# Transformer block: cross attention, sigmoid self attention, quantised convolutional feed-forward

A Trainium2 kernel in raw Bass, and a series of changes to it. Each change is traced through the code, then its result is given.

The kernel runs one transformer block in stages, each with its own SBUF and PSUM tensors from an `ExitStack`, its own semaphores, and one `nc.Block()` that gives each engine a program. In `add_projection`, PE accumulates eight token tiles into two alternating PSUM tensors `y_ps`, and the vector engine adds each one to `xb` and stores it in `x_sb`. The first call of `add_projection` also quantises two feed-forward weights. ACT sums absolute values, PE adds the sums across partitions with a matrix of ones into PSUM tensor `total`, and the vector engine rounds each weight in four pieces. Counting semaphores such as `y_done`, `x_done`, `summed` and `total_done` order the engines inside a block.

## The inputs

The reference program's inputs, by name, type and shape:

~~~text
x: float32 [2, 512, 512]
ctx_768: float32 [2, 8192, 384]
L0_xattn_Wq: float32 [512, 512]
L0_xattn_bq: float32 [512]
L0_xattn_Wk: float32 [512, 384]
L0_xattn_bk: float32 [512]
L0_xattn_Wv: float32 [512, 384]
L0_xattn_bv: float32 [512]
L0_xattn_Wo: float32 [512, 512]
L0_xattn_bo: float32 [512]
L0_attn_w_q: float32 [512, 512]
L0_attn_w_k: float32 [512, 512]
L0_attn_w_v: float32 [512, 512]
L0_attn_g_q: float32 [32]
L0_attn_g_k: float32 [32]
L0_attn_w_o: float32 [512, 512]
L0_attn_b_o: float32 [512]
L0_attn_gamma: float32 [512]
L0_attn_beta: float32 [512]
L0_ffn_w1: float32 [2048, 512]
L0_ffn_conv_w: float32 [2048, 1, 3]
L0_ffn_conv_b: float32 [2048]
L0_ffn_w2: float32 [512, 2048]
~~~

## The kernel

This version passes the check below. Parts that the changes do not touch are left out, as marked.

~~~python
import math
from contextlib import ExitStack
import numpy as np
import concourse.bass as bass
from concourse import mybir
from concourse.alu_op_type import AluOpType as ALU
ACT = mybir.ActivationFunctionType
AX = mybir.AxisListType
F32 = mybir.dt.float32
F32R = mybir.dt.float32r
BF16 = mybir.dt.bfloat16
P = 128
B = 2
T = 512
D = 512
DC = 384
NKV = 8192
NH = 16
HD = D // NH
G = D // P
J = P // HD
KQ = D // P
KC = DC // P
NT = B * T // P
TPS = T // P
CH = 512
TPC = CH // P
NCH = NKV // CH
BG = B * G
PAIRS = J // 2
UNITS = TPC * PAIRS
NHID = 2048
HT = NHID // P
SCALE = 1.0 / math.sqrt(HD)
LN_EPS = 1e-5
ROWS = 3 * HD + 2
class Stage:
    def __init__(self, nc, ctx, tag):
        self.nc, self.ctx, self.tag = nc, ctx, tag
    def sb(self, name, shape, dt=F32):
        return self.ctx.enter_context(self.nc.sbuf_tensor(f"{self.tag}_{name}", shape, dt))
    def ps(self, name, shape, dt=F32):
        return self.ctx.enter_context(self.nc.psum_tensor(f"{self.tag}_{name}", shape, dt))
    def sem(self, name):
        return self.nc.alloc_semaphore(f"{self.tag}_{name}")
# ... lines 46 to 113 left out
            def _(sp):
                sp.dma_start(x_sb[:, :, :], x.rearrange("b (t p) d -> p (b t) d", p=P)).then_inc(x_loaded, 16)
                sp.dma_start(wq[:, :, :], wqT.rearrange("(k p) n -> p k n", p=P)).then_inc(wq_loaded, 16)
                sp.dma_start(bq[:, :], bqT).then_inc(wq_loaded, 16)
                context.load_weights(sp)
                sp.wait_ge(context.w_split, 4)
                for s in range(2):
                    context.load(sp, s, s)
                for n in range(0, BG, 2):
                    for to, part, done in ((qh_d, qh, q_copied), (ql_d, ql, ql_done)):
                        sp.wait_ge(done, n + 2)
                        sp.dma_start(to[:, n:n + 2, :], part[:, n:n + 2, :].bitcast(F32)).then_inc(stored, 16)
                sp.wait_ge(stored, BG * 16)
            @block.gpsimd
            def _(pool):
                make_identity(pool, ident, id_zeroed, id_ready)
                pool.wait_ge(mv_done, NT)
                inverse_root(pool, rstd[:, :], mv[:, :, 1], LN_EPS, half[:, 0:NT], root_step, rstd_done)
                context.clear_queries(pool)
                for s in range(2):
                    context.low_part(pool, s, s)
            @block.vector
            def _(dve):
                dve.wait_ge(x_loaded, 16)
                for t in range(NT):
                    dve.bn_stats(stats[:, t, :], x_sb[:, t, :]).then_inc(stats_done, 1)
                for t in range(NT):
                    dve.wait_ge(stats_done, t + 1)
                    dve.bn_aggr(mv[:, t, :], stats[:, t, :]).then_inc(mv_done, 1)
                dve.wait_ge(rstd_done, 1)
                for t in range(NT):
                    dve.tensor_scalar(xn[:, t, :], x_sb[:, t, :], mv[:, t, 0:1], rstd[:, t:t + 1],
                                      ALU.subtract, ALU.mult).then_inc(xn_done, 1)
                dve.wait_ge(wq_loaded, 32)
                dve.tensor_scalar(bqs[:, :], bq[:, :], SCALE, None, ALU.mult).then_inc(bias_scaled, 1)
                context.split_weights(dve)
                for n in range(BG):
                    dve.wait_ge(q_copied, n + 1)
                    dve.tensor_tensor(ql[:, n, :], qf[:, n, :], qh[:, n, :].bitcast(F32),
                                      ALU.subtract).then_inc(ql_done, 1)
            @block.tensor
            def _(pe):
                pe.wait_ge(id_ready, 1)
                for t in range(NT):
                    pe.wait_ge(xn_done, t + 1)
                    if t >= 2:
                        pe.wait_ge(turned_sb, t - 1)
                    for k in range(KQ):
                        last = pe.transpose(t_ps[t % 2][:, k, :], xn[:, t, k * P:(k + 1) * P], ident[:, :])
                    last.then_inc(turned, 1)
                pe.wait_ge(wq_loaded, 32)
                for n in range(BG):
                    b, g = divmod(n, G)
                    pe.wait_ge(turned_sb, (b + 1) * TPS)
                    if n >= 2:
                        pe.wait_ge(q_copied, n - 1)
                    for k in range(KQ):
                        last = pe.matmul(q_ps[n % 2][:, :], wq[:, k, g * P:(g + 1) * P],
                                         xnT[:, k, b * T:(b + 1) * T], start=(k == 0), stop=(k == KQ - 1))
                    last.then_inc(q_done, 1)
            @block.scalar
            def _(act):
                for t in range(NT):
                    act.wait_ge(turned, t + 1)
                    act.activation(xnT[:, :, t * P:(t + 1) * P], t_ps[t % 2][:, :, :], ACT.Copy).then_inc(turned_sb, 1)
                act.wait_ge(bias_scaled, 1)
                for n in range(BG):
                    if n == BG // 2:
                        for s in range(2):
                            context.high_part(act, 0, s)
                    g = n % G
                    act.wait_ge(q_done, n + 1)
                    act.activation(qf[:, n, :], q_ps[n % 2][:, :], ACT.Identity, bias=bqs[:, g:g + 1], scale=SCALE)
                    act.activation(qh[:, n, :], q_ps[n % 2][:, :], ACT.Identity, bias=bqs[:, g:g + 1],
                                   scale=SCALE).then_inc(q_copied, 1)
def project_context(nc, ident, context, bkT, qh_d, kh_d, kl_d, v_d, shift_h_d, shift_l_d):
    with ExitStack() as ctx:
# ... lines 191 to 218 left out
        NS = TPC * G * PAIRS
        HS = NS // 2
        NB = NH * TPS // 8
        PASSES = ((0, 0), (0, 1), (1, 0))
        NPROD = 2 * G * KC * len(PASSES)
        UNIT = KC * len(PASSES)
# ... lines 225 to 232 left out
        with nc.Block() as block:
# ... lines 234 to 266 left out
            def _(pool):
                def low_keys(c, s, stores):
                    pool.wait_ge(k_stored[s], stores * 32)
                    pool.wait_ge(k_copied, (c + 1) * (2 * G) + 2)
                    pool.tensor_tensor(kl[:, s, :, :], kf[:, s, :, :], kh[:, s, :, :].bitcast(F32),
                                       ALU.subtract).then_inc(kl_done, 1)
                pool.tensor_copy(identb[:, :], ident[:, :]).then_inc(identb_set, 1)
                with pool.Fori(0, B * NCH // 2 - 1) as i:
                    for s in range(2):
                        low_keys(i * 2 + s, s, i)
                        context.low_part(pool, i * 2 + (s + 2), s)
                for s in range(2):
                    low_keys(B * NCH - 2 + s, s, B * NCH // 2 - 1)
# ... lines 280 to 319 left out
            def _(pe):
# ... lines 321 to 352 left out
                for b in range(B):
# ... lines 354 to 375 left out
                    pe.wait_ge(mx_done, (b + 1) * NB)
                    pe.transpose(s_ps[0][:, 0, 0:P], mx[:, :], ident[:, :]).then_inc(row_done, 1)
                    pe.wait_ge(negated, b + 1)
            @block.vector
            def _(dve):
# ... lines 381 to 383 left out
                for b in range(B):
# ... lines 385 to 403 left out
                    dve.wait_ge(shift_stored, b * 32)
                    dve.tensor_scalar(shift[:, :], s_ps[0][0:NH * TPS, 0, 0:P], -1.0, None, ALU.mult).then_inc(negated, 1)
                    dve.wait_ge(negated, b + 1)
                    dve.tensor_copy(shift_h[:, :], shift[:, :]).then_inc(split_h, 1)
# ... lines 408 to 410 left out
def attend(nc, qh_d, ql_d, kh_d, kl_d, v_d, shift_h_d, shift_l_d, ot_d, prefetch=None):
    with ExitStack() as ctx:
        m = Stage(nc, ctx, "a")
        NP = 8
        SLOTS = [u % 3 for u in range(2 * UNITS - 1)] + [1]
        BY_PE = 2 * UNITS - 2
        NU = NCH * UNITS
# ... lines 418 to 438 left out
        PV_CREDIT = NP
        SUM_CREDIT = NP - 1
        FINISH = NP
        SUMS = BY_PE
        def sums(n):
            whole, rest = divmod(n, 2 * UNITS)
            return whole * SUMS + min(rest, BY_PE) + SUM_CREDIT
# ... lines 446 to 458 left out
        with nc.Block() as block:
# ... lines 460 to 499 left out
            def _(pool):
                pool.memset(ones[:, :], 1.0).then_inc(ones_set, 1)
                pool.memset(zeros[:, :].bitcast(F32), 0.0).then_inc(ones_set, 1)
                for s in range(2):
                    pool.wait_ge(ones_set, s + 2)
                    pool.memset(ks[3 * HD:ROWS, s, :, :].bitcast(F32), 1.0).then_inc(ones_set, 1)
                if prefetch:
                    to, source = prefetch
                    pool.wait_ge(s_done, NU)
                    pool.dma_start(to, source.rearrange("(k p) n -> p k n", p=P)).then_inc(prefetched, 16)
                    pool.wait_ge(prefetched, 16)
# ... lines 511 to 592 left out
            def _(act):
# ... lines 594 to 603 left out
                def two_chunks(n, r, half, i, first):
                    for u in range(2 * UNITS):
                        c2 = n * (NCH // 2) + i
                        act.wait_ge(s_done, c2 * (2 * UNITS) + (u + 1))
                        act.wait_ge(summed, c2 * SUMS + sums(u - NP + 1))
                        act.wait_ge(pv_done, c2 * (2 * UNITS) + (u - NP + 1 + PV_CREDIT))
                        act.activation(pr[:, u % NP, :, :], s_ps[SLOTS[u]][:, :, :], ACT.Exp).then_inc(exp_done, 1)
# ... lines 611 to 623 left out
            def _(dve):
                dve.sem_inc(summed, SUM_CREDIT)
                def divide(n, r):
                    dve.wait_ge(den_copied, n + 1)
                    dve.reciprocal(inv[:, :], den[:, :]).then_inc(den_inverted, 1)
                    dve.wait_ge(o_copied, n + 1)
                    dve.wait_ge(den_inverted, n + 1)
                    dve.tensor_tensor(ot[:, r, :], ot[:, r, :], inv[:, :], ALU.mult).then_inc(divided, 1)
                def two_chunks(n, r, i, first):
                    for tile in range(BY_PE // PAIRS):
                        c2 = n * (NCH // 2) + i
                        u, k = tile * PAIRS, tile % 2
                        dve.wait_ge(exp_done, c2 * (2 * UNITS) + (u + 2))
                        to = total[:, r, k, :, :]
                        unit = pr[:, u % NP:u % NP + 2, :, :].rearrange("p u e t -> p (u e) t")
                        if first and tile < 2:
                            dve.tensor_copy(to, unit).then_inc(summed, 2)
                        else:
                            dve.wait_ge(summed, c2 * SUMS + sums(max(u - 2, 0)))
                            dve.tensor_tensor(to, unit, to, ALU.add).then_inc(summed, 2)
                def group(n, r, half):
                    two_chunks(n, r, 0, True)
                    if not is_group(n, 0):
                        divide(n - 1, 1 - r)
                    with dve.Fori(1, NCH // 2) as i:
                        two_chunks(n, r, i, False)
                every_group(dve, group)
                divide(BG - 1, 1)
MAGIC = 1.5 * 2.0 ** 23
def every_partition(row):
    return row.rearrange("(a n) -> a n", a=1).broadcast_to([P, row.shape[0]])
class WeightQuantiser:
    PIECES = 4
    def __init__(self, m, w, source, q, ones, wmean):
        self.w, self.source, self.q, self.ones, self.wmean = w, source, q, ones, wmean
        self.sums, self.inv = m.sb("sums", [P, 2]), m.sb("inv", [P, 2])
        self.total = m.ps("total", [P, 2])
        self.loaded, self.ones_set, self.summed, self.total_done = (
            m.sem("loaded"), m.sem("ones_set"), m.sem("summed"), m.sem("total_done"))
        self.step, self.scaled, self.rounded = m.sem("step"), m.sem("scaled"), m.sem("rounded")
    def sync(self, sp):
        sp.dma_start(self.w[1][:, :].rearrange("p (k n) -> p k n", k=HT),
                     self.source.rearrange("(k p) n -> p k n", p=P)).then_inc(self.loaded, 16)
    def gpsimd(self, pool):
        pool.memset(self.ones[:, :], 1.0).then_inc(self.ones_set, 1)
    def scalar(self, act):
        for i in range(2):
            if i:
                act.wait_ge(self.loaded, 16)
            act.activation(self.q[i], self.w[i][:, :], ACT.Abs, accum_out=self.sums[:, i:i + 1]).then_inc(self.summed, 1)
    def tensor(self, pe, i):
        if i == 0:
            pe.wait_ge(self.ones_set, 1)
        pe.wait_ge(self.summed, i + 1)
        pe.matmul(self.total[:, i:i + 1], self.ones[:, :], self.sums[:, i:i + 1], start=True, stop=True).then_inc(self.total_done, 1)
    def vector_mean(self, dve, i):
        dve.wait_ge(self.total_done, i + 1)
        dve.tensor_scalar(self.wmean[:, i:i + 1], self.total[:, i:i + 1], 1.0 / (D * NHID), 1e-5,
                          ALU.mult, ALU.max).then_inc(self.step, 1)
        dve.wait_ge(self.step, 2 * i + 1)
        dve.reciprocal(self.inv[:, i:i + 1], self.wmean[:, i:i + 1]).then_inc(self.step, 1)
        dve.wait_ge(self.step, 2 * i + 2)
    def vector(self, dve, n):
        i, k = divmod(n, self.PIECES)
        if k == 0:
            self.vector_mean(dve, i)
        cols = D * NHID // P // self.PIECES
        w = self.w[i][:, k * cols:(k + 1) * cols]
        dve.tensor_scalar(w, w, self.inv[:, i:i + 1], MAGIC, ALU.mult, ALU.add).then_inc(self.scaled, 1)
        dve.wait_ge(self.scaled, n + 1)
        dve.tensor_scalar(w, w, MAGIC, 1.0, ALU.subtract, ALU.min).then_inc(self.rounded, 1)
        dve.wait_ge(self.rounded, n + 1)
        dve.tensor_scalar(self.q[i][:, k * cols:(k + 1) * cols], w, -1.0, None, ALU.max)
def add_projection(nc, x_sb, ot, source, wT, bias, bvT, tag, weights=None):
    with ExitStack() as ctx:
        m = Stage(nc, ctx, tag)
        w = m.sb("w", [P, G, D])
        bias_sb = m.sb("bias", [P, D])
        bv = m.sb("bv", [P, G])
        xb = m.sb("xb", [P, NT, D])
        y_ps = [m.ps(f"y{i}", [P, D]) for i in range(2)]
        ot_loaded, w_loaded, bias_loaded = m.sem("ot_loaded"), m.sem("w_loaded"), m.sem("bias_loaded")
        ot_ready, x_biased, y_done, x_done = m.sem("ot_ready"), m.sem("x_biased"), m.sem("y_done"), m.sem("x_done")
        quantiser = WeightQuantiser(m, *weights) if weights else None
        with nc.Block() as block:
            @block.sync
            def _(sp):
                sp.dma_start(bias_sb[:, :], every_partition(bias)).then_inc(bias_loaded, 16)
                if source is not None:
                    sp.dma_start(ot[:, :, :], source.rearrange("n p t -> p n t")).then_inc(ot_loaded, 16)
                    sp.dma_start(bv[:, :], bvT).then_inc(ot_loaded, 16)
                sp.dma_start(w[:, :, :], wT.rearrange("(g p) n -> p g n", p=P)).then_inc(w_loaded, 16)
                if quantiser:
                    quantiser.sync(sp)
            @block.gpsimd
            def _(pool):
                if quantiser:
                    quantiser.gpsimd(pool)
                pool.wait_ge(bias_loaded, 16)
                for t in range(NT):
                    pool.tensor_tensor(xb[:, t, :], x_sb[:, t, :], bias_sb[:, :], ALU.add).then_inc(x_biased, 1)
            @block.vector
            def _(dve):
                if source is not None:
                    dve.wait_ge(ot_loaded, 32)
                    for n in range(BG):
                        dve.tensor_scalar(ot[:, n, :], ot[:, n, :], bv[:, n % G:n % G + 1], None,
                                          ALU.add).then_inc(ot_ready, 1)
                for t in range(NT):
                    dve.wait_ge(y_done, t + 1)
                    dve.wait_ge(x_biased, t + 1)
                    dve.tensor_tensor(x_sb[:, t, :], y_ps[t % 2][:, :], xb[:, t, :], ALU.add).then_inc(x_done, 1)
                    if quantiser:
                        quantiser.vector(dve, t)
            @block.scalar
            def _(act):
                if quantiser:
                    quantiser.scalar(act)
            @block.tensor
            def _(pe):
                if quantiser:
                    quantiser.tensor(pe, 0)
                pe.wait_ge(w_loaded, 16)
                for t in range(NT):
                    b, q = divmod(t, TPS)
                    if source is not None:
                        pe.wait_ge(ot_ready, (b + 1) * G)
                    if t >= 2:
                        pe.wait_ge(x_done, t - 1)
                    for g in range(G):
                        last = pe.matmul(y_ps[t % 2][:, :], ot[:, b * G + g, q * P:(q + 1) * P], w[:, g, :],
                                         start=(g == 0), stop=(g == G - 1))
                    last.then_inc(y_done, 1)
                    if quantiser and t == NT // 2 - 1:
                        quantiser.tensor(pe, 1)
def project_self(nc, x_sb, ident, w_q, w_k, w_v, gammaT, betaT, q_sb, k_sb, v_sb):
    PASSES = ((0, 0), (1, 0), (0, 1))
    with ExitStack() as ctx:
        m = Stage(nc, ctx, "s")
        wh = [m.sb(f"wh{i}", [P, KQ, D], F32R) for i in range(3)]
        wl = [m.sb(f"wl{i}", [P, KQ, D], F32R) for i in range(3)]
        w = [a[:, 0:KQ, :] for a in (q_sb, k_sb, v_sb)]
        gam, bet = m.sb("gamma", [P, KQ]), m.sb("beta", [P, KQ])
# ... lines 767 to 786 left out
        with nc.Block() as block:
            @block.sync
            def _(sp):
                for s, columns in ((gam, gammaT), (bet, betaT)):
                    sp.dma_start(s[:, :], columns).then_inc(g_loaded, 16)
                for i, a in enumerate((w_q, w_k, w_v)):
                    sp.dma_start(w[i], a.rearrange("(k p) n -> p k n", p=P)).then_inc(w_loaded[i], 16)
            @block.gpsimd
            def _(pool):
                pool.memset(half[:, :], -0.5).then_inc(root_step, 1)
                for n in range(2 * B):
                    r, b = divmod(n, B)
                    tiles = slice(b * TPS, (b + 1) * TPS)
                    pool.wait_ge(mv_done, (n + 1) * TPS)
                    pool.tensor_scalar(rstd[r][:, tiles], mv[r][:, tiles, 1], LN_EPS, None, ALU.add).then_inc(root_step, 1)
                    pool.wait_ge(root_step, n + 2)
                    pool.tensor_tensor(rstd[r][:, tiles], rstd[r][:, tiles], half[:, tiles], ALU.pow).then_inc(rstd_done, 1)
                low_weights(pool, 0)
            @block.vector
            def _(dve):
# ... lines 807 to 814 left out
                def normalise(r, b, source, to, done):
                    dve.wait_ge(rstd_done, r * B + b + 1)
                    for t in range(b * TPS, (b + 1) * TPS):
                        dve.tensor_scalar(to[:, t, :], source[:, t, :], mv[r][:, t, 0:1], rstd[r][:, t:t + 1],
                                          ALU.subtract, ALU.mult).then_inc(done, 1)
                for b in range(B):
                    statistics(0, b, x_sb, None)
# ... lines 822 to 862 left out
            def _(act):
                for i in range(3):
                    act.wait_ge(w_loaded[i], 16)
                    act.activation(wh[i][:, :, :], w[i], ACT.Copy).then_inc(wh_done, 1)
                def copy_turned(t):
                    act.wait_ge(turned, t + 1)
                    if t >= 2:
                        act.wait_ge(p_done, 3 * (t - 1))
                        act.wait_ge(low_done, 2 * (t - 1))
                    act.activation(xT[0][:, t % 2, 0, :, :], t_ps[t % 2 * 2][:, :, :], ACT.Copy).then_inc(high_done, 1)
                    for k in range(KQ):
                        act.activation(xg[:, t % 2, k, :], t_ps[t % 2 * 2 + 1][:, k, :], ACT.Identity,
                                       bias=bet[:, k:k + 1], scale=gam[:, k:k + 1]).then_inc(scaled, 1)
                    act.wait_ge(scaled, KQ * (t + 1))
                    act.activation(xT[1][:, t % 2, 0, :, :], xg[:, t % 2, :, :], ACT.Copy).then_inc(high_done, 1)
                act.wait_ge(g_loaded, 32)
                copy_turned(0)
                for t in range(NT):
                    if t + 1 < NT:
                        copy_turned(t + 1)
                    for i, out in enumerate((q_sb, k_sb, v_sb)):
                        act.wait_ge(p_done, 3 * t + i + 1)
                        act.activation(out[:, t, :], p_ps[i][:, :], ACT.Copy).then_inc(p_copied, 1)
def normalise_heads(nc, ident, g_q, g_k, q_sb, k_sb, v_sb, parts_d, gT):
    NHT = NT * NH
    HALF = NHT // B
    PASSES = ((0, 0), (0, 1), (1, 0))
    with ExitStack() as ctx:
        m = Stage(nc, ctx, "h")
        gk = m.sb("gk", [P, HD])
        gcol = m.sb("gcol", [P, 1])
        mask = m.sb("mask", [P, P])
        gm = m.sb("gm", [P, P])
        gmp = [m.sb(f"gmp{i}", [P, P], F32R) for i in range(2)]
        work = m.sb("work", [P, NHT, HD])
        ss = [m.sb(f"ss{i}", [P, NHT]) for i in range(2)]
        root = [m.sb(f"root{i}", [P, NHT]) for i in range(2)]
        newton = m.sb("newton", [P, NHT])
        gate = m.sb("gate", [P, NHT])
        high = [m.sb(f"high{i}", [P, BG, T], F32R) for i in range(2)]
        low = [m.sb(f"low{i}", [P, BG, T], F32R) for i in range(2)]
        t_ps = [m.ps(f"tps{i}", [P, KQ, P]) for i in range(5)]
        l_ps = [m.ps(f"lps{i}", [P, T]) for i in range(2)]
        g_loaded, mask_set, gm_done, step = m.sem("g_loaded"), m.sem("mask_set"), m.sem("gm_done"), m.sem("step")
        squared, summed, ss_done, root_done = m.sem("squared"), m.sem("summed"), m.sem("ss_done"), m.sem("root_done")
        hat_done, turned, high_done, low_done = m.sem("hat_done"), m.sem("turned"), m.sem("high_done"), m.sem("low_done")
        q_logits, q_gated, gT_done = m.sem("q_logits"), m.sem("q_gated"), m.sem("gT_done")
        k_logits, k_gated, gate_done, stored = m.sem("k_logits"), m.sem("k_gated"), m.sem("gate_done"), m.sem("stored")
        heads = [a[:, :, :].rearrange("p t (h d) -> p (t h) d", d=HD) for a in (k_sb, q_sb, v_sb)]
        with nc.Block() as block:
            @block.sync
            def _(sp):
                sp.dma_start(gk[:, :], every_partition(g_k)).then_inc(g_loaded, 16)
                for j in range(J):
                    sp.dma_start(gcol[j * HD:(j + 1) * HD, :], g_q.rearrange("(n a) -> n a", a=1)).then_inc(g_loaded, 16)
                for i in range(2):
                    for b in range(B):
                        groups = slice(b * G, (b + 1) * G)
                        for part, done in ((0, high_done), (1, low_done)):
                            sp.wait_ge(done, i * NT + (b + 1) * TPS)
                            sp.dma_start(parts_d[2 * (1 - i) + part][:, groups, :],
                                         (high, low)[part][i][:, groups, :].bitcast(F32)).then_inc(stored, 16)
                sp.wait_ge(stored, 4 * B * 16)
            @block.gpsimd
            def _(pool):
                pool.memset(mask[:, :], 0.0).then_inc(mask_set, 1)
                pool.wait_ge(mask_set, 1)
                for j in range(J):
                    pool.memset(mask[j * HD:(j + 1) * HD, j * HD:(j + 1) * HD], 1.0).then_inc(mask_set, 1)
            @block.vector
            def _(dve):
                done = [0]
                def chained(i):
                    i.then_inc(step, 1)
                    done[0] += 1
                    dve.wait_ge(step, done[0])
# ... lines 939 to 944 left out
                def key_logits():
                    chained(dve.tensor_tensor(work[:, :, :], heads[0], gk[:, :].unsqueeze(1).broadcast_to([P, NHT, HD]), ALU.mult))
                    dve.tensor_reduce(gate[:, :], work[:, :, :], AX.X, ALU.add).then_inc(k_logits, 1)
                def sum_squares(n, b):
                    dve.wait_ge(squared, n * B + b + 1)
                    part = slice(b * HALF, (b + 1) * HALF)
                    dve.tensor_reduce(ss[n][:, part], work[:, part, :], AX.X, ALU.add).then_inc(summed, 1)
                def clip(n):
                    dve.wait_ge(summed, (n + 1) * B)
# ... lines 954 to 961 left out
                def normalise(n):
                    for b in range(B):
                        part = slice(b * HALF, (b + 1) * HALF)
                        dve.tensor_tensor(heads[n][:, part, :], heads[n][:, part, :],
                                          root[n][:, part].unsqueeze(2).broadcast_to([P, HALF, HD]),
                                          ALU.mult).then_inc(hat_done, 1)
                def low_parts(n):
                    for t in range(NT):
# ... lines 970 to 980 left out
                sum_squares(1, 1)
                clip(1)
                gate_matrix()
                inverse(1)
                normalise(1)
                low_parts(0)
                low_parts(1)
                dve.wait_ge(hat_done, B)
                key_logits()
                dve.wait_ge(k_gated, 1)
                chained(dve.tensor_scalar(gate[:, :], gate[:, :], 0.75, 0.25, ALU.mult, ALU.add))
                dve.tensor_tensor(heads[2], heads[2], gate[:, :].unsqueeze(2).broadcast_to([P, NHT, HD]), ALU.mult)
                for n in range(BG):
                    dve.wait_ge(q_gated, n + 1)
                    dve.tensor_scalar(gT[:, n, :], gT[:, n, :], 0.75, 0.25, ALU.mult, ALU.add)
            @block.scalar
            def _(act):
                for n in range(2):
                    for b in range(B):
                        part = slice(b * HALF, (b + 1) * HALF)
                        if n:
                            act.wait_ge(summed, b + 1)
                        act.activation(work[:, part, :], heads[n][:, part, :], ACT.Square).then_inc(squared, 1)
                for n in range(2):
                    act.wait_ge(ss_done, n + 1)
                    act.activation(root[n][:, :], ss[n][:, :], ACT.Sqrt).then_inc(root_done, 1)
                for n in range(2 * NT):
                    i, t = divmod(n, NT)
                    b, q = divmod(t, TPS)
                    act.wait_ge(turned, n + 1)
                    act.activation(high[i][:, b * G:(b + 1) * G, q * P:(q + 1) * P], t_ps[n % 5][:, :, :],
                                   ACT.Copy).then_inc(high_done, 1)
                for n in range(BG):
                    act.wait_ge(q_logits, n + 1)
                    act.activation(gT[:, n, :], l_ps[n % 2][:, :], ACT.Sigmoid).then_inc(q_gated, 1)
                act.wait_ge(k_logits, 1)
                act.activation(gate[:, :], gate[:, :], ACT.Sigmoid).then_inc(k_gated, 1)
            @block.tensor
            def _(pe):
                def turn(n):
                    i, t = divmod(n, NT)
                    pe.wait_ge(hat_done, i * B + t // TPS + 1)
                    if n >= 5:
                        pe.wait_ge(low_done, n - 4)
                    for k in range(KQ):
                        last = pe.transpose(t_ps[n % 5][:, k, :], (k_sb, q_sb)[i][:, t, k * P:(k + 1) * P], ident[:, :])
                    last.then_inc(turned, 1)
                for n in range(2 * NT):
                    turn(n)
                pe.wait_ge(gm_done, 1)
                pe.wait_ge(low_done, 2 * NT)
                for n in range(BG):
                    if n >= 2:
                        pe.wait_ge(q_gated, n - 1)
                    for r, (gp, hp) in enumerate(PASSES):
                        last = pe.matmul(l_ps[n % 2][:, :], gmp[gp][:, :], (high, low)[hp][1][:, n, :],
                                         start=(r == 0), stop=(r == len(PASSES) - 1))
                    last.then_inc(q_logits, 1)
def attend_self(nc, parts_d, v_sb, gT, fT):
    NR = 6
    with ExitStack() as ctx:
        m = Stage(nc, ctx, "r")
        qs = m.sb("qs", [3 * HD, 2, J, T], F32R)
        ks = m.sb("ks", [3 * HD, 2, J, T], F32R)
        res = m.sb("res", [P, NR, 2, T])
        bias = m.sb("bias", [P, 1])
        s_ps = [m.ps(f"s{i}", [P, 2, T]) for i in range(3)]
        o_ps = [m.ps(f"o{i}", [P, T]) for i in range(2)]
        loaded = [m.sem(f"loaded{i}") for i in range(2)]
        bias_set, s_done, r_done, v_done, f_done = m.sem("bias_set"), m.sem("s_done"), m.sem("r_done"), m.sem("v_done"), m.sem("f_done")
        NU = TPS * PAIRS
        N = BG * NU
        qh_v, ql_v, kh_v, kl_v = (a.rearrange("(j p) n t -> n p j t", p=HD) for a in parts_d)
        with nc.Block() as block:
            @block.sync
            def _(sp):
                for n in range(BG):
                    if n >= 2:
                        sp.wait_ge(s_done, (n - 1) * NU)
                    for stack, parts in ((ks, (kh_v, kh_v, kl_v)), (qs, (qh_v, ql_v, qh_v))):
                        for r, part in enumerate(parts):
                            sp.dma_start(stack[r * HD:(r + 1) * HD, n % 2, :, :].bitcast(F32), part[n]).then_inc(loaded[n % 2], 16)
            @block.gpsimd
            def _(pool):
                pool.memset(bias[:, :], -2 * 15.0 * 0.27).then_inc(bias_set, 1)
            @block.tensor
            def _(pe):
                def scores(n):
                    bg, r = divmod(n, NU)
                    kt, pair = divmod(r, PAIRS)
                    if r == 0:
                        pe.wait_ge(loaded[bg % 2], (bg // 2 + 1) * 96)
                    if n >= 3:
                        pe.wait_ge(r_done, n - 2)
# ... lines 1075 to 1079 left out
                scores(0)
                scores(1)
                for n in range(N):
                    bg, r = divmod(n, NU)
                    kt, pair = divmod(r, PAIRS)
                    b, g = divmod(bg, G)
                    if n + 2 < N:
                        scores(n + 2)
                    pe.wait_ge(r_done, n + 1)
                    if r == 0 and bg >= 2:
                        pe.wait_ge(f_done, bg - 1)
                    for e in range(2):
                        j = pair * 2 + e
                        last = pe.matmul(o_ps[bg % 2][j * HD:(j + 1) * HD, :],
                                         v_sb[:, b * TPS + kt, (g * J + j) * HD:(g * J + j + 1) * HD],
                                         res[:, n % NR, e, :], start=(kt == 0), stop=(kt == TPS - 1))
                    last.then_inc(v_done, 1)
            @block.scalar
            def _(act):
                act.wait_ge(bias_set, 1)
                for n in range(N):
                    act.wait_ge(s_done, n + 1)
                    if n >= NR:
                        act.wait_ge(v_done, n - NR + 1)
                    act.activation(res[:, n % NR, :, :], s_ps[n % 3][:, :, :], ACT.Sigmoid,
                                   bias=bias[:, 0:1], scale=30.0).then_inc(r_done, 1)
            @block.vector
            def _(dve):
                for bg in range(BG):
                    dve.wait_ge(v_done, (bg + 1) * NU)
                    dve.tensor_tensor(fT[:, bg, :], o_ps[bg % 2][:, :], gT[:, bg, :], ALU.mult).then_inc(f_done, 1)
def feed_forward(nc, x_sb, ident, ones, w1q, w2q, wmean, conv_w, conv_b, out):
    with ExitStack() as ctx:
        m = Stage(nc, ctx, "f")
        cw, cb = m.sb("cw", [P, HT, 3]), m.sb("cb", [P, HT])
        w1r = m.sb("w1r", [P, KQ, NHID], F32R)
        stats, mv = m.sb("stats", [P, NT, 6]), m.sb("mv", [P, NT, 2])
        rstd, half = m.sb("rstd", [P, NT]), m.sb("half", [P, NT])
        amax, scale, inv = m.sb("amax", [P, NT]), m.sb("scale", [P, NT]), m.sb("inv", [P, NT])
# ... lines 1119 to 1130 left out
        NHP = 4
        h_ps = [m.ps(f"h{i}", [P, B, T]) for i in range(NHP)]
        ps = [h_ps[i // 2][:, i % 2, :] for i in range(8)]
        S = m.sem
# ... lines 1135 to 1145 left out
        with nc.Block() as block:
            @block.sync
            def _(sp):
                sp.dma_start(cw[:, :, :], conv_w.rearrange("(h p) a k -> p h (a k)", p=P)).then_inc(c_loaded, 16)
                sp.dma_start(cb[:, :], conv_b).then_inc(c_loaded, 16)
                o = out.rearrange("b (t p) d -> (b t) p d", p=P)
                for t in range(NT):
                    sp.wait_ge(y_done, t + 1)
                    sp.dma_start(o[t], x_sb[:, t, :]).then_inc(stored, 16)
                sp.wait_ge(stored, NT * 16)
            @block.gpsimd
            def _(pool):
                for i in range(2):
                    pool.memset(magic[:, i:i + 1], (MAGIC, -MAGIC)[i]).then_inc(magic_set, 1)
                pool.wait_ge(mv_done, NT)
                inverse_root(pool, rstd[:, :], mv[:, :, 1], LN_EPS, half[:, :], root_step, rstd_done)
            @block.vector
            def _(dve):
# ... lines 1164 to 1169 left out
                for t in range(NT):
                    dve.tensor_scalar(xn[:, t, :], x_sb[:, t, :], mv[:, t, 0:1], rstd[:, t:t + 1],
                                      ALU.subtract, ALU.mult).then_inc(xn_done, 1)
                for t in range(NT):
                    dve.wait_ge(xn_done, t + 1)
                    dve.tensor_reduce(amax[:, t:t + 1], xn[:, t, :], AX.X, ALU.max,
                                      apply_absolute_value=True).then_inc(amax_done, 1)
                dve.wait_ge(amax_done, NT)
                dve.tensor_scalar(amax[:, :], amax[:, :], 1e-5, None, ALU.max).then_inc(tok_step, 1)
                dve.wait_ge(tok_step, 1)
                dve.reciprocal(scale[:, :], amax[:, :]).then_inc(tok_step, 1)
                dve.tensor_scalar(inv[:, :], amax[:, :], 1.0 / 127.0, wmean[:, 0:1], ALU.mult, ALU.mult).then_inc(tok_step, 1)
                dve.wait_ge(tok_step, 3)
                dve.tensor_scalar(scale[:, :], scale[:, :], 127.0, None, ALU.mult).then_inc(tok_step, 1)
                dve.wait_ge(tok_step, 4)
                def low_part(t):
# ... lines 1186 to 1190 left out
                for t in range(NT + 5):
                    if t < NT:
                        dve.tensor_scalar(xn[:, t, :], xn[:, t, :], scale[:, t:t + 1], MAGIC, ALU.mult, ALU.add).then_inc(round_step, 1)
                    if 1 <= t <= NT:
                        dve.wait_ge(round_step, t)
                        dve.tensor_scalar(xn[:, t - 1, :], xn[:, t - 1, :], MAGIC, 127.0, ALU.subtract, ALU.min).then_inc(x_clipped, 1)
                    if 2 <= t <= NT + 1:
                        dve.wait_ge(x_clipped, t - 1)
                        dve.tensor_scalar(xn[:, t - 2, :], xn[:, t - 2, :], -128.0, inv[:, t - 2:t - 1], ALU.max, ALU.mult).then_inc(x_rounded, 1)
                    if t >= 5:
                        low_part(t - 5)
# ... lines 1202 to 1207 left out
                for i in range(HT):
                    f, c = h_ps[i % NHP], conv[:, i % 2, :, :]
                    dve.wait_ge(mid_done, i + 1)
                    dve.scalar_tensor_tensor(out=c[:, :, 1:T], in0=f[:, :, 0:T - 1], scalar=cw[:, i, 0:1],
                                             in1=c[:, :, 1:T], op0=ALU.mult, op1=ALU.add).then_inc(left_done, 1)
                    if i >= 2:
                        compare(i - 2)
                    dve.wait_ge(left_done, i + 1)
                    dve.scalar_tensor_tensor(out=c[:, :, 0:T - 1], in0=f[:, :, 1:T], scalar=cw[:, i, 2:3],
                                             in1=c[:, :, 0:T - 1], op0=ALU.mult, op1=ALU.add).then_inc(conv_done, 1)
                compare(HT - 2)
                compare(HT - 1)
# ... lines 1220 to 1225 left out
                dve.reciprocal(scale[:, :], top_tok[:, :]).then_inc(all_step, 1)
                dve.tensor_scalar(a_tok[:, :], top_tok[:, :], 1.0 / 127.0, wmean[:, 1:2], ALU.mult, ALU.mult).then_inc(all_step, 1)
                dve.wait_ge(all_step, 4)
                dve.tensor_scalar(scale[:, :], scale[:, :], 127.0, None, ALU.mult).then_inc(all_step, 1)
                dve.wait_ge(all_step, 5)
                dve.tensor_tensor(diag, ident[:, :].unsqueeze(1).broadcast_to([P, NT, P]),
                                  scale[:, :].unsqueeze(2).broadcast_to([P, NT, P]), ALU.mult).then_inc(diag_done, 1)
                dve.wait_ge(scale_copied, 1)
                for i in range(HT + 1):
                    if i < HT:
                        f = hs[:, i, :, :].rearrange("p b t -> p (b t)")
                        dve.tensor_tensor(f, f, scale_all[:, :], ALU.mult).then_inc(mult_done, 1)
                    if i:
                        f = hs[:, i - 1, :, :].rearrange("p b t -> p (b t)")
# ... lines 1240 to 1242 left out
                for t in range(NT):
                    dve.scalar_tensor_tensor(out=x_sb[:, t, :], in0=ps[t], scalar=a_tok[:, t:t + 1],
                                             in1=x_sb[:, t, :], op0=ALU.mult, op1=ALU.add).then_inc(y_done, 1)
            @block.scalar
            def _(act):
# ... lines 1248 to 1316 left out
def build(nc, x, ctxT, wqT, bqT, wkT, bkT, wvT, bvT, woT, bo, w_q, w_k, w_v, g_q, g_k, w_o, b_o,
          gammaT, betaT, w1T, conv_w, conv_b, w2T, out):
    def scratch(name, shape):
        return nc.dram_tensor(name, shape, F32, kind="Internal").ap()
# ... lines 1321 to 1326 left out
    with ExitStack() as ctx:
# ... lines 1328 to 1343 left out
            ot = n.sb("ot", [P, BG, T])
            ternary = [a[:, :, :].rearrange("p k n -> p (k n)") for a in (w1q, w2q)]
            add_projection(nc, x_sb, ot, ot_d, woT, bo, bvT, "o", ((w1, w2), w2T, ternary, ones, wmean))
        nc.clear_and_free_semaphores(nc.allocated_since(stages_start))
        nc.all_engine_barrier()
        with ExitStack() as inner:
            n = Stage(nc, inner, "self")
            q_sb, k_sb, v_sb = n.sb("q", [P, NT, D]), n.sb("k", [P, NT, D]), n.sb("v", [P, NT, D])
            project_self(nc, x_sb, ident, w_q, w_k, w_v, gammaT, betaT, q_sb, k_sb, v_sb)
            gT = n.sb("gT", [P, BG, T])
            normalise_heads(nc, ident, g_q, g_k, q_sb, k_sb, v_sb, parts_d, gT)
            fT = n.sb("fT", [P, BG, T])
            attend_self(nc, parts_d, v_sb, gT, fT)
            add_projection(nc, x_sb, fT, None, w_o, b_o, None, "p")
        feed_forward(nc, x_sb, ident, ones, w1q, w2q, wmean, conv_w, conv_b, out)
def kernel(x, ctx_768, L0_xattn_Wq, L0_xattn_bq, L0_xattn_Wk, L0_xattn_bk, L0_xattn_Wv, L0_xattn_bv,
           L0_xattn_Wo, L0_xattn_bo, L0_attn_w_q, L0_attn_w_k, L0_attn_w_v, L0_attn_g_q, L0_attn_g_k,
           L0_attn_w_o, L0_attn_b_o, L0_attn_gamma, L0_attn_beta, L0_ffn_w1, L0_ffn_conv_w,
           L0_ffn_conv_b, L0_ffn_w2):
    import concourse.bacc as bacc
    from concourse.bass_utils import run_bass_kernel_spmd
    def columns(a, n):
        return a.reshape(n, P).T
# ... lines 1367 to 1381 left out
    for name, a in arrays.items():
        a = np.ascontiguousarray(a)
        feed[f"in_{name}"] = a
        args.append(nc.dram_tensor(f"in_{name}", a.shape, mybir.dt.from_np(a.dtype), kind="ExternalInput").ap())
    args.append(nc.dram_tensor("out", (B, T, D), F32, kind="ExternalOutput").ap())
# ... lines 1387 to 1389 left out
~~~

## The check

Each version is built for the chip and then run in the instruction-level simulator with its race detector on. The run must end, and the outputs must be finite and agree with the reference within bounds. A version can fail by a data race (a PSUM bank conflict among them), a semaphore race, a deadlock, NaN or inf, wrong values, a read of memory that it has not written, or a refusal by the build. The simulator fills memory that was never written with NaN and refuses most reads of bytes that still belong to an earlier tile.

## Change 1, to the kernel above

~~~diff
--- before.py
+++ after.py
@@ -657,7 +657,7 @@
     def __init__(self, m, w, source, q, ones, wmean):
         self.w, self.source, self.q, self.ones, self.wmean = w, source, q, ones, wmean
         self.sums, self.inv = m.sb("sums", [P, 2]), m.sb("inv", [P, 2])
-        self.total = m.ps("total", [P, 2])
+        self.total = [m.ps(f"total{i}", [P, D]) for i in range(2)]
         self.loaded, self.ones_set, self.summed, self.total_done = (
             m.sem("loaded"), m.sem("ones_set"), m.sem("summed"), m.sem("total_done"))
         self.step, self.scaled, self.rounded = m.sem("step"), m.sem("scaled"), m.sem("rounded")
@@ -675,10 +675,10 @@
         if i == 0:
             pe.wait_ge(self.ones_set, 1)
         pe.wait_ge(self.summed, i + 1)
-        pe.matmul(self.total[:, i:i + 1], self.ones[:, :], self.sums[:, i:i + 1], start=True, stop=True).then_inc(self.total_done, 1)
+        pe.matmul(self.total[i][:, 0:1], self.ones[:, :], self.sums[:, i:i + 1], start=True, stop=True).then_inc(self.total_done, 1)
     def vector_mean(self, dve, i):
         dve.wait_ge(self.total_done, i + 1)
-        dve.tensor_scalar(self.wmean[:, i:i + 1], self.total[:, i:i + 1], 1.0 / (D * NHID), 1e-5,
+        dve.tensor_scalar(self.wmean[:, i:i + 1], self.total[i][:, 0:1], 1.0 / (D * NHID), 1e-5,
                           ALU.mult, ALU.max).then_inc(self.step, 1)
         dve.wait_ge(self.step, 2 * i + 1)
         dve.reciprocal(self.inv[:, i:i + 1], self.wmean[:, i:i + 1]).then_inc(self.step, 1)
@@ -705,6 +705,7 @@
         ot_loaded, w_loaded, bias_loaded = m.sem("ot_loaded"), m.sem("w_loaded"), m.sem("bias_loaded")
         ot_ready, x_biased, y_done, x_done = m.sem("ot_ready"), m.sem("x_biased"), m.sem("y_done"), m.sem("x_done")
         quantiser = WeightQuantiser(m, *weights) if weights else None
+        QUANTISED = ((3,), (), (4,), (5,), (6,), (7,))
         with nc.Block() as block:
             @block.sync
             def _(sp):
@@ -729,12 +730,16 @@
                     for n in range(BG):
                         dve.tensor_scalar(ot[:, n, :], ot[:, n, :], bv[:, n % G:n % G + 1], None,
                                           ALU.add).then_inc(ot_ready, 1)
+                if quantiser:
+                    for n in range(3):
+                        quantiser.vector(dve, n)
                 for t in range(NT):
                     dve.wait_ge(y_done, t + 1)
                     dve.wait_ge(x_biased, t + 1)
                     dve.tensor_tensor(x_sb[:, t, :], y_ps[t % 2][:, :], xb[:, t, :], ALU.add).then_inc(x_done, 1)
-                    if quantiser:
-                        quantiser.vector(dve, t)
+                    if quantiser and t < len(QUANTISED):
+                        for n in QUANTISED[t]:
+                            quantiser.vector(dve, n)
             @block.scalar
             def _(act):
                 if quantiser:
@@ -754,7 +759,7 @@
                         last = pe.matmul(y_ps[t % 2][:, :], ot[:, b * G + g, q * P:(q + 1) * P], w[:, g, :],
                                          start=(g == 0), stop=(g == G - 1))
                     last.then_inc(y_done, 1)
-                    if quantiser and t == NT // 2 - 1:
+                    if quantiser and t == 1:
                         quantiser.tensor(pe, 1)
 def project_self(nc, x_sb, ident, w_q, w_k, w_v, gammaT, betaT, q_sb, k_sb, v_sb):
     PASSES = ((0, 0), (1, 0), (0, 1))
~~~

The change gives each weight mean its own PSUM tensor in `total`, issues the second sum matmul after tile 1, and moves the calls of `quantiser.vector` earlier, by the table `QUANTISED`. Two things are to be checked: whether each wait on `total_done` in `vector_mean` is met without PE waiting on a later `x_done`, and whether the matmul into `total[1]` shares no bank with the read of `total[0]`.

Piece 0 now stands before DVE's tile loop and needs `total_done` at 1. On PE `quantiser.tensor(pe, 0)` stands before the first tile and waits only for `ones_set` and `summed` at 1, from Pool's memset and ACT's first pass. Piece 4 follows the addition of tile 2 and needs a count of 2. Its matmul stands after tile 1 on PE. Tiles 0 and 1 skip `pe.wait_ge(x_done, t - 1)`, and ACT raises `summed` to 2 after `loaded` alone. Neither count depends on `x_done`, so both waits are met.

Each `m.ps(f"total{i}", [P, D])` holds 512 fp32 per partition, which is 2048 bytes or one whole bank. The PSUM page of the Trainium skill places collisions per bank and quadrant. DVE's read of `total[0]` and PE's write of `total[1]` may therefore coincide safely.

Each read follows its own matmul through `total_done`. The pieces still run from 0 to 7 in order, so `scaled` and `rounded` reach `n + 1` and `step` reaches 1 to 4 as each wait expects.

Verdict: it passes the check.

Result: the version passed the check.

## Change 2, to the kernel above

~~~diff
--- before.py
+++ after.py
@@ -754,7 +754,7 @@
                         last = pe.matmul(y_ps[t % 2][:, :], ot[:, b * G + g, q * P:(q + 1) * P], w[:, g, :],
                                          start=(g == 0), stop=(g == G - 1))
                     last.then_inc(y_done, 1)
-                    if quantiser and t == NT // 2 - 1:
+                    if quantiser and t == 1:
                         quantiser.tensor(pe, 1)
 def project_self(nc, x_sb, ident, w_q, w_k, w_v, gammaT, betaT, q_sb, k_sb, v_sb):
     PASSES = ((0, 0), (1, 0), (0, 1))
~~~

The change issues the second `quantiser.tensor` call on PE after tile 1 of the projection, where it came after tile 3. Two things are to be checked: whether the matmul into `total[:, 1:2]` is ordered after the vector engine's read of `total[:, 0:1]` in `vector_mean`, and whether `summed` reaches 2 without any work that waits on PE's later tiles.

Both sums are columns of `m.ps("total", [P, 2])`, 8 bytes per partition in one bank. DVE reads column 0 in `vector_mean` for piece 0, which `quantiser.vector(dve, t)` calls after the addition of tile 0. PE's waits before the moved matmul are `ones_set` at 1, `summed` at 1, `w_loaded` at 16, `ot_ready` at 4 and `summed` at 2, since `pe.wait_ge(x_done, t - 1)` begins at tile 2.

Only `ot_ready` comes from DVE. Its count of 4 marks the fourth of eight bias additions, all of which precede the read. PE can therefore finish tile 1 and write `total[:, 1:2]` while DVE reads `total[:, 0:1]`. The PSUM page of the Trainium skill says that such a pair in one bank and quadrant collides even on disjoint columns, and that the read can return wrong data.

ACT raises `summed` to 2 after `act.wait_ge(self.loaded, 16)`, fed by SP's DMA. That needs no later PE tile, so nothing deadlocks, but it carries no news of DVE's read. The accesses to `total` race.

Verdict: it fails with a data race.

Result: the version failed with a data race.

~~~text
PsumBankConflict: PSUM bank conflict (core 0): PE WRITE(o_total) and the earlier DVE READ(o_total) both use PSUM bank 2, partitions 0-31, and nothing orders them: the earlier instruction is DVE instruction #1560 and engine PE is only synchronized with DVE instructions through #1554. Two engines may not access one 2048-byte PSUM bank within the same 32-partition quadrant at the same time, reads included and whether or not their bytes overlap (here partitions 0-127 on DVE and 0-127 on PE): the bank is one single-ported RAM per partition and the hardware does not arbitrate. On trn2 the NEFF runs to completion and NRT reports TRAINIUM_NC_ERROR_TYPE_PSUM_COLLISION (NRT_EXEC_COMPLETED_WITH_ERR, code 1004), a colliding read can return corrupted data and a colliding Activation or DVE write is mostly dropped; measured for every pairing of a PE write, an Activation read or write and a DVE read or write in one block, clean across quadrants and across banks. Order the two with a semaphore wait, or put them on different banks. (neuron-cc's scheduler fences such pairs, in a pass concourse does not run; Tile serializes the accesses to each PSUM bank.)
[cut]
~~~

## Change 3, on top of change 1

~~~diff
--- before.py
+++ after.py
@@ -657,7 +657,7 @@
     def __init__(self, m, w, source, q, ones, wmean):
         self.w, self.source, self.q, self.ones, self.wmean = w, source, q, ones, wmean
         self.sums, self.inv = m.sb("sums", [P, 2]), m.sb("inv", [P, 2])
-        self.total = [m.ps(f"total{i}", [P, D]) for i in range(2)]
+        self.total = m.ps("total", [P, 2])
         self.loaded, self.ones_set, self.summed, self.total_done = (
             m.sem("loaded"), m.sem("ones_set"), m.sem("summed"), m.sem("total_done"))
         self.step, self.scaled, self.rounded = m.sem("step"), m.sem("scaled"), m.sem("rounded")
@@ -675,10 +675,10 @@
         if i == 0:
             pe.wait_ge(self.ones_set, 1)
         pe.wait_ge(self.summed, i + 1)
-        pe.matmul(self.total[i][:, 0:1], self.ones[:, :], self.sums[:, i:i + 1], start=True, stop=True).then_inc(self.total_done, 1)
+        pe.matmul(self.total[:, i:i + 1], self.ones[:, :], self.sums[:, i:i + 1], start=True, stop=True).then_inc(self.total_done, 1)
     def vector_mean(self, dve, i):
         dve.wait_ge(self.total_done, i + 1)
-        dve.tensor_scalar(self.wmean[:, i:i + 1], self.total[i][:, 0:1], 1.0 / (D * NHID), 1e-5,
+        dve.tensor_scalar(self.wmean[:, i:i + 1], self.total[:, i:i + 1], 1.0 / (D * NHID), 1e-5,
                           ALU.mult, ALU.max).then_inc(self.step, 1)
         dve.wait_ge(self.step, 2 * i + 1)
         dve.reciprocal(self.inv[:, i:i + 1], self.wmean[:, i:i + 1]).then_inc(self.step, 1)
@@ -759,7 +759,7 @@
                         last = pe.matmul(y_ps[t % 2][:, :], ot[:, b * G + g, q * P:(q + 1) * P], w[:, g, :],
                                          start=(g == 0), stop=(g == G - 1))
                     last.then_inc(y_done, 1)
-                    if quantiser and t == 1:
+                    if quantiser and t == NT // 2 - 1:
                         quantiser.tensor(pe, 1)
 def project_self(nc, x_sb, ident, w_q, w_k, w_v, gammaT, betaT, q_sb, k_sb, v_sb):
     PASSES = ((0, 0), (1, 0), (0, 1))
~~~

The change puts both weight sums back into one PSUM tensor `total` and issues the second sum matmul after tile 3, keeping the `QUANTISED` schedule. Two things are to be checked: whether PE reaches that matmul while the vector engine waits for `total_done` at piece 4, and whether the `x_done` waits order the read of `total[:, 0:1]` before the matmul into `total[:, 1:2]`.

`QUANTISED[2]` is `(4,)`, so DVE reaches piece 4 after the addition of tile 2 and waits there for `total_done` at 2. The additions of tiles 0, 1 and 2 stand before that wait, and each increments `x_done`. On PE tile 3 needs `x_done` at 2, which is the addition of tile 1. PE therefore passes tile 3 and reaches `quantiser.tensor(pe, 1)`, whose `summed` at 2 ACT raises after `loaded`. `total_done` becomes 2 with no circle.

DVE reads `total[:, 0:1]` in piece 0, ahead of the tile loop. That read increments `step`, and `dve.wait_ge(self.step, 2 * i + 1)` holds DVE until it has completed. Both additions that bring `x_done` to 2 come after it.

PE passes that count before tile 3, and the sum matmul stands behind tile 3. The TensorE page of the Trainium skill says that matmuls start in program order. The read of column 0 has therefore ended before the shared bank is written. Column 1 is read after `total_done` at 2, behind the last write of `total`.

Verdict: it passes the check.

Result: the version passed the check.

## Change 4, on top of change 3

~~~diff
--- before.py
+++ after.py
@@ -759,7 +759,7 @@
                         last = pe.matmul(y_ps[t % 2][:, :], ot[:, b * G + g, q * P:(q + 1) * P], w[:, g, :],
                                          start=(g == 0), stop=(g == G - 1))
                     last.then_inc(y_done, 1)
-                    if quantiser and t == NT // 2 - 1:
+                    if quantiser and t == 1:
                         quantiser.tensor(pe, 1)
 def project_self(nc, x_sb, ident, w_q, w_k, w_v, gammaT, betaT, q_sb, k_sb, v_sb):
     PASSES = ((0, 0), (1, 0), (0, 1))
~~~

The change issues the second sum matmul on PE after tile 1, with both sums in one tensor `total` and the `QUANTISED` schedule kept. Two things are to be checked: whether piece 4 finds `total_done` at 2 without a circular wait, and whether some semaphore holds the matmul into `total[:, 1:2]` until `vector_mean` has read `total[:, 0:1]`.

Piece 4 follows the addition of tile 2 on DVE and waits for `total_done` at 2. PE's second sum matmul stands after tile 1. Tiles 0 and 1 skip `pe.wait_ge(x_done, t - 1)`, and ACT raises `summed` to 2 after `loaded` at 16. None of this depends on piece 4, so the wait is met.

`m.ps("total", [P, 2])` keeps both columns in one bank on all 128 partitions. DVE reads `total[:, 0:1]` in piece 0, behind the eight `ot` additions and ahead of the tile loop. After the first sum matmul PE waits for `w_loaded` at 16, `ot_ready` at 4 and `summed` at 2. The count 4 marks the fourth addition, with four more still ahead of the read. `step`, which the read increments, is waited for on DVE alone.

PE may thus issue the eight matmuls of tiles 0 and 1 and then write `total[:, 1:2]` while DVE's `tensor_scalar` is reading `total[:, 0:1]`. Separate columns do not help, because two engines in one bank and quadrant collide. The pair is a data race.

Verdict: it fails with a data race.

Result: the version failed with a data race.

~~~text
PsumBankConflict: PSUM bank conflict (core 0): PE WRITE(o_total) and the earlier DVE READ(o_total) both use PSUM bank 2, partitions 0-31, and nothing orders them: the earlier instruction is DVE instruction #1559 and engine PE is only synchronized with DVE instructions through #1554. Two engines may not access one 2048-byte PSUM bank within the same 32-partition quadrant at the same time, reads included and whether or not their bytes overlap (here partitions 0-127 on DVE and 0-127 on PE): the bank is one single-ported RAM per partition and the hardware does not arbitrate. On trn2 the NEFF runs to completion and NRT reports TRAINIUM_NC_ERROR_TYPE_PSUM_COLLISION (NRT_EXEC_COMPLETED_WITH_ERR, code 1004), a colliding read can return corrupted data and a colliding Activation or DVE write is mostly dropped; measured for every pairing of a PE write, an Activation read or write and a DVE read or write in one block, clean across quadrants and across banks. Order the two with a semaphore wait, or put them on different banks. (neuron-cc's scheduler fences such pairs, in a pass concourse does not run; Tile serializes the accesses to each PSUM bank.)
[cut]
~~~

## Change 5, on top of change 1

~~~diff
--- before.py
+++ after.py
@@ -888,7 +888,7 @@
                     for i, out in enumerate((q_sb, k_sb, v_sb)):
                         act.wait_ge(p_done, 3 * t + i + 1)
                         act.activation(out[:, t, :], p_ps[i][:, :], ACT.Copy).then_inc(p_copied, 1)
-def normalise_heads(nc, ident, g_q, g_k, q_sb, k_sb, v_sb, parts_d, gT):
+def normalise_heads(nc, ident, g_q, g_k, q_sb, k_sb, parts_d, gate, gT):
     NHT = NT * NH
     HALF = NHT // B
     PASSES = ((0, 0), (0, 1), (1, 0))
@@ -903,7 +903,6 @@
         ss = [m.sb(f"ss{i}", [P, NHT]) for i in range(2)]
         root = [m.sb(f"root{i}", [P, NHT]) for i in range(2)]
         newton = m.sb("newton", [P, NHT])
-        gate = m.sb("gate", [P, NHT])
         high = [m.sb(f"high{i}", [P, BG, T], F32R) for i in range(2)]
         low = [m.sb(f"low{i}", [P, BG, T], F32R) for i in range(2)]
         t_ps = [m.ps(f"tps{i}", [P, KQ, P]) for i in range(5)]
@@ -911,9 +910,9 @@
         g_loaded, mask_set, gm_done, step = m.sem("g_loaded"), m.sem("mask_set"), m.sem("gm_done"), m.sem("step")
         squared, summed, ss_done, root_done = m.sem("squared"), m.sem("summed"), m.sem("ss_done"), m.sem("root_done")
         hat_done, turned, high_done, low_done = m.sem("hat_done"), m.sem("turned"), m.sem("high_done"), m.sem("low_done")
-        q_logits, q_gated, gT_done = m.sem("q_logits"), m.sem("q_gated"), m.sem("gT_done")
-        k_logits, k_gated, gate_done, stored = m.sem("k_logits"), m.sem("k_gated"), m.sem("gate_done"), m.sem("stored")
-        heads = [a[:, :, :].rearrange("p t (h d) -> p (t h) d", d=HD) for a in (k_sb, q_sb, v_sb)]
+        q_logits, q_gated = m.sem("q_logits"), m.sem("q_gated")
+        k_logits, stored = m.sem("k_logits"), m.sem("stored")
+        heads = [a[:, :, :].rearrange("p t (h d) -> p (t h) d", d=HD) for a in (k_sb, q_sb)]
         with nc.Block() as block:
             @block.sync
             def _(sp):
@@ -992,12 +991,6 @@
                 low_parts(1)
                 dve.wait_ge(hat_done, B)
                 key_logits()
-                dve.wait_ge(k_gated, 1)
-                chained(dve.tensor_scalar(gate[:, :], gate[:, :], 0.75, 0.25, ALU.mult, ALU.add))
-                dve.tensor_tensor(heads[2], heads[2], gate[:, :].unsqueeze(2).broadcast_to([P, NHT, HD]), ALU.mult)
-                for n in range(BG):
-                    dve.wait_ge(q_gated, n + 1)
-                    dve.tensor_scalar(gT[:, n, :], gT[:, n, :], 0.75, 0.25, ALU.mult, ALU.add)
             @block.scalar
             def _(act):
                 for n in range(2):
@@ -1019,7 +1012,7 @@
                     act.wait_ge(q_logits, n + 1)
                     act.activation(gT[:, n, :], l_ps[n % 2][:, :], ACT.Sigmoid).then_inc(q_gated, 1)
                 act.wait_ge(k_logits, 1)
-                act.activation(gate[:, :], gate[:, :], ACT.Sigmoid).then_inc(k_gated, 1)
+                act.activation(gate[:, :], gate[:, :], ACT.Sigmoid)
             @block.tensor
             def _(pe):
                 def turn(n):
@@ -1041,7 +1034,7 @@
                         last = pe.matmul(l_ps[n % 2][:, :], gmp[gp][:, :], (high, low)[hp][1][:, n, :],
                                          start=(r == 0), stop=(r == len(PASSES) - 1))
                     last.then_inc(q_logits, 1)
-def attend_self(nc, parts_d, v_sb, gT, fT):
+def attend_self(nc, parts_d, v_sb, gate, gT, fT):
     NR = 6
     with ExitStack() as ctx:
         m = Stage(nc, ctx, "r")
@@ -1052,6 +1045,7 @@
         s_ps = [m.ps(f"s{i}", [P, 2, T]) for i in range(3)]
         o_ps = [m.ps(f"o{i}", [P, T]) for i in range(2)]
         loaded = [m.sem(f"loaded{i}") for i in range(2)]
+        affine, v_gated, gT_gated = m.sem("affine"), m.sem("v_gated"), m.sem("gT_gated")
         bias_set, s_done, r_done, v_done, f_done = m.sem("bias_set"), m.sem("s_done"), m.sem("r_done"), m.sem("v_done"), m.sem("f_done")
         NU = TPS * PAIRS
         N = BG * NU
@@ -1091,6 +1085,8 @@
                     if n + 2 < N:
                         scores(n + 2)
                     pe.wait_ge(r_done, n + 1)
+                    if n == 0:
+                        pe.wait_ge(v_gated, 1)
                     if r == 0 and bg >= 2:
                         pe.wait_ge(f_done, bg - 1)
                     for e in range(2):
@@ -1110,7 +1106,15 @@
                                    bias=bias[:, 0:1], scale=30.0).then_inc(r_done, 1)
             @block.vector
             def _(dve):
+                dve.tensor_scalar(gate[:, :], gate[:, :], 0.75, 0.25, ALU.mult, ALU.add).then_inc(affine, 1)
+                dve.wait_ge(affine, 1)
+                v_heads = v_sb[:, :, :].rearrange("p t (h d) -> p (t h) d", d=HD)
+                dve.tensor_tensor(v_heads, v_heads, gate[:, :].unsqueeze(2).broadcast_to([P, NT * NH, HD]),
+                                  ALU.mult).then_inc(v_gated, 1)
                 for bg in range(BG):
+                    dve.tensor_scalar(gT[:, bg, :], gT[:, bg, :], 0.75, 0.25, ALU.mult, ALU.add).then_inc(gT_gated, 1)
+                for bg in range(BG):
+                    dve.wait_ge(gT_gated, bg + 1)
                     dve.wait_ge(v_done, (bg + 1) * NU)
                     dve.tensor_tensor(fT[:, bg, :], o_ps[bg % 2][:, :], gT[:, bg, :], ALU.mult).then_inc(f_done, 1)
 def feed_forward(nc, x_sb, ident, ones, w1q, w2q, wmean, conv_w, conv_b, out):
@@ -1355,10 +1359,10 @@
             n = Stage(nc, inner, "self")
             q_sb, k_sb, v_sb = n.sb("q", [P, NT, D]), n.sb("k", [P, NT, D]), n.sb("v", [P, NT, D])
             project_self(nc, x_sb, ident, w_q, w_k, w_v, gammaT, betaT, q_sb, k_sb, v_sb)
-            gT = n.sb("gT", [P, BG, T])
-            normalise_heads(nc, ident, g_q, g_k, q_sb, k_sb, v_sb, parts_d, gT)
+            gT, gate = n.sb("gT", [P, BG, T]), n.sb("gate", [P, NT * NH])
+            normalise_heads(nc, ident, g_q, g_k, q_sb, k_sb, parts_d, gate, gT)
             fT = n.sb("fT", [P, BG, T])
-            attend_self(nc, parts_d, v_sb, gT, fT)
+            attend_self(nc, parts_d, v_sb, gate, gT, fT)
             add_projection(nc, x_sb, fT, None, w_o, b_o, None, "p")
         feed_forward(nc, x_sb, ident, ones, w1q, w2q, wmean, conv_w, conv_b, out)
 def kernel(x, ctx_768, L0_xattn_Wq, L0_xattn_bq, L0_xattn_Wk, L0_xattn_bk, L0_xattn_Wv, L0_xattn_bv,
~~~

The change moves the scaling of `gate`, `v_sb` and `gT` from `normalise_heads` into `attend_self`, with `gate` allocated by the caller. Two things are to be checked: whether the Sigmoid into `gate`, which no longer increments a semaphore, has finished before `attend_self` reads `gate`, and whether every PE read of `v_sb` comes after `v_gated` is raised.

The local `gate = m.sb("gate", [P, NHT])` is removed, so `key_logits` and the Sigmoid write the caller's `gate`, `NT * NH` = 128 columns, which stays allocated through `attend_self`. Inside the block ACT waits for `k_logits` before the Sigmoid. The reader is DVE in the next function's `nc.Block()`.

In the version it starts from, DVE scales `heads[2]`, a view of `v_sb`, with no `then_inc`, and PE reads `v_sb` in `attend_self`, which receives none of the `h` semaphores. That version passes, so the end of a block orders one engine's compute before another's in the next block. The Sigmoid has therefore finished.

PE reads `v_sb` in the matmul into `o_ps`. At `n == 0` it first passes `pe.wait_ge(v_gated, 1)`, and the matmuls of `n` from 1 to 63 follow in program order. DVE raises `v_gated` after waiting only for its own `affine`, so no circle forms. Its eight `gT_gated` increments also precede the first `v_done` wait, and each product waits for its own `gT` slice.

Verdict: it passes the check.

Result: the version passed the check.
